# A change to a kernel

A Trainium2 kernel in raw Bass. Each change is traced through the code before it is run; then its result is given, and at the end why.

## The inputs

From the reference program:

~~~python
kernel_name = 'mk_adj_preln_d1_adj_r2_351932'
_drawn_inputs = setup_inputs
def setup_inputs(seed: int=0):
    np.random.seed(seed)
    _w = jnp.asarray
    def _rec_inputs():
        import jax
        import jax.numpy as jnp
        _gk = jax.random.key(seed)
        x = 0.0001732 + 1 * jax.random.normal(jax.random.fold_in(_gk, 1), (5120, 64), jnp.float32)
        _w = (1.0 + jnp.arange(5120, dtype=jnp.float32)) ** (-0.5)
        _w = _w / _w.mean()
        _pij = jnp.clip(0.00078125 * _w[:, None] * _w[None, :], 0.0, 1.0)
        _a = jax.random.uniform(jax.random.fold_in(_gk, 2), (5120, 5120)) < _pij
        _af = _a.astype(jnp.float32)
        _af = _af * jax.random.uniform(jax.random.fold_in(_gk, 3), (5120, 5120), jnp.float32, 0.05, 0.02)
        adj = _af
        return (x, adj)
    x, adj = _rec_inputs()
    def _L0_gnn_setup():
        import jax, jax.numpy as jnp
        import numpy as np
        N_USERS = 2048
        N_ITEMS = 3072
        EMB = 64
        LN_EPS = 1e-05
        key = jax.random.key(seed)
        ks = jax.random.split(key, 10)
        N = N_USERS + N_ITEMS
        ego = jax.random.normal(ks[0], (N, EMB), jnp.float32)
        adj = (jax.random.uniform(ks[1], (N, N), jnp.float32) < 0.01).astype(jnp.float32) * 0.02
        xav = float(np.sqrt(6.0 / (EMB + EMB)))
        W_u = jax.random.uniform(ks[2], (EMB, EMB), jnp.float32, -xav, xav)
        W_i = jax.random.uniform(ks[3], (EMB, EMB), jnp.float32, -xav, xav)
        diag_u = jax.random.uniform(ks[4], (N_USERS,), jnp.float32, 0.99, 1.01)
        diag_i = jax.random.uniform(ks[5], (N_ITEMS,), jnp.float32, 0.99, 1.01)
        par_u = jax.random.uniform(ks[6], (2,), jnp.float32, 0.0, 0.99)
        par_i = jax.random.uniform(ks[7], (2,), jnp.float32, 0.0, 0.99)
        ln_gamma = jnp.ones((EMB,), jnp.float32)
        ln_beta = jnp.zeros((EMB,), jnp.float32)
        return {'ego_embeddings': ego, 'adj': adj, 'W_u': W_u, 'diag_u': diag_u, 'par_u': par_u, 'W_i': W_i, 'diag_i': diag_i, 'par_i': par_i, 'ln_gamma': ln_gamma, 'ln_beta': ln_beta}
    _L0_gnn_all = _L0_gnn_setup()
    _L0_gnn_in = {k: v for k, v in _L0_gnn_all.items() if k in ('W_u', 'diag_u', 'par_u', 'W_i', 'diag_i', 'par_i', 'ln_gamma', 'ln_beta')}
    del _L0_gnn_all
    return {'x': x, 'adj': adj, 'L0_gnn_W_u': _L0_gnn_in['W_u'], 'L0_gnn_diag_u': _L0_gnn_in['diag_u'], 'L0_gnn_par_u': _L0_gnn_in['par_u'], 'L0_gnn_W_i': _L0_gnn_in['W_i'], 'L0_gnn_diag_i': _L0_gnn_in['diag_i'], 'L0_gnn_par_i': _L0_gnn_in['par_i'], 'L0_gnn_ln_gamma': _L0_gnn_in['ln_gamma'], 'L0_gnn_ln_beta': _L0_gnn_in['ln_beta']}
def setup_inputs(seed=0):
    import zlib
    import numpy as np
    out = dict(_drawn_inputs(seed))
    spreads = {'L0_gnn_ln_gamma': (1.0, 0.2), 'L0_gnn_ln_beta': (0.0, 0.1)}
    factors = {'L0_gnn_diag_u': 8.0, 'L0_gnn_W_i': 2.924, 'L0_gnn_diag_i': 8.0}
    for name, (base, spread) in spreads.items():
        noise = np.random.default_rng([zlib.crc32(name.encode()), seed]).standard_normal(out[name].shape)
        drawn = base * np.exp(spread * noise) if base else spread * noise
        out[name] = jnp.asarray(drawn.astype(out[name].dtype))
    for name, factor in factors.items():
        out[name] = (out[name] * factor).astype(out[name].dtype)
    return out
~~~

## The kernel

This version passes the check below. Parts that the changes do not touch are left out, as marked.

~~~python
import itertools
from contextlib import ExitStack
import concourse.bass as bass
from concourse import mybir
P = 128
N = 5120
D = 64
N_USERS = 2048
Q = 32
QUADRANTS = P // Q
ROWS = 1024
GROUPS = N // ROWS
GT = ROWS // P
HALF = GT // 2
WIDE = 256
PANELS = N // WIDE
LAST = PANELS - 1
BLOCKS = WIDE // P
STRIPS = WIDE // Q
TURNED = GROUPS - 1
LOADED = GROUPS - 1
TILES = N // P
USER_GROUPS = N_USERS // ROWS
BANK = 512
WEIGHTS = TILES + 4
GAMMA = WEIGHTS + 2 * P
SMALL = GAMMA + 2 * D + 1
UNITS = ((0, 4), (4, 8), (8, 16), (16, 24), (24, 32), (32, 40))
LATER = len(UNITS)
PAIRED = 4
FIRST_HALF = PAIRED // 2
LAST_HALF = LAST // 2 - 1
ORDER = (0, 1, 4, 2, 3)
EARLY = 2
TURNS = (0, 1, 3, 2)
BEHIND = 2
SUMMED = (4, 3)
FORMS = 4
SUMS = 4 * len(SUMMED)
LEFT = 6
LANES = (((1, 0), (1, 1), (1, 2), (1, 3), (2, 0), (2, 1), (2, 2)),
         ((5, 0), (5, 1), (5, 2), (5, 3), (3, 0), (6, 2), (6, 3)),
         ((6, 0), (6, 1), (4, 0), (4, 1), (4, 2), (4, 3), (2, 3)),
         ((7, 0), (7, 1), (7, 2), (7, 3), (3, 1), (3, 2), (3, 3)))
WARM = 4
SCRATCH = 256
LN_EPS = 1e-5
F32 = mybir.dt.float32
ALU = mybir.AluOpType
ACT = mybir.ActivationFunctionType
AX = mybir.AxisListType
def gnn_layer(nc, x, small, adj_rows, adj_cols, adj_last, out):
    ctx = ExitStack()
    with ctx:
        def sb(name, shape):
            return ctx.enter_context(nc.sbuf_tensor(name, shape, F32))
        def ps(name, shape):
            return ctx.enter_context(nc.psum_tensor(name, shape, F32))
        def sem(name):
            return ctx.enter_context(nc.semaphore(name))
# ... lines 61 to 67 left out
        smalls = sb("smalls", [P, SMALL])
# ... lines 69 to 78 left out
        tokens = sb("tokens", [P, 2, GT, D])
        def in_sums(n):
            return sums[:, n].rearrange("p k c -> p (k c)")
# ... lines 82 to 91 left out
        h_across = natural[:, 1, 0].rearrange("p t c -> p (t c)").rearrange("p (m k q i) -> p m k q i", m=TURNED,
                                                                            k=HALF, q=QUADRANTS)
        t_total = sb("t_total", [Q, STRIPS])
        t_high = sb("t_high", [D, 2 * WIDE])
        t_sum = sb("t_sum", [D, 2 * WIDE])
        other = sb("other", [2 * Q, WIDE])[Q:2 * Q, :]
        sixth = smalls[Q:2 * Q, WEIGHTS:GAMMA]
        t = tokens.rearrange("p a (b u) d -> p a b u d", b=BLOCKS)
        h_acc = ps("h_acc", [P, GROUPS, BANK])
        t_acc = ps("t_acc", [P, 2, BANK])
        x_acc = ps("x_acc", [P, BANK])
        first_v, fifth = (x_acc[Q * lane:Q * (lane + 1), 0:WIDE] for lane in range(2))
        uv = x_acc[Q:2 * Q, WIDE:2 * WIDE]
        s_x = [sem(f"s_x{u}") for u in range(LATER)]
        s_small = sem("s_small")
        s_norm = sem("s_norm")
# ... lines 108 to 131 left out
        s_first = sem("s_first")
        s_strips = sem("s_strips")
        s_forms = sem("s_forms")
        s_sums = sem("s_sums")
        s_sixth = sem("s_sixth")
        s_other = sem("s_other")
        s_e_total = sem("s_e_total")
        s_e_centred = sem("s_e_centred")
        s_u = sem("s_u")
        s_v = sem("s_v")
        s_v_low = sem("s_v_low")
        s_t_left = sem("s_t_left")
        s_t_high = sem("s_t_high")
        s_t_sum = sem("s_t_sum")
        s_t_turned = sem("s_t_turned")
        s_t_total = sem("s_t_total")
        s_t_part = sem("s_t_part")
        s_t = sem("s_t")
        s_loaded_done = sem("s_loaded_done")
        s_strips_done = sem("s_strips_done")
# ... lines 152 to 165 left out
        s_out = sem("s_out")
        def pairs(eng, pair):
            with eng.Fori(FIRST_HALF + 1, LAST_HALF + 1) as half:
                pair(half)
        def firsts(g, m):
            return GROUPS * g + m + 1
        def firsts_pair(half, m):
            return 2 * (GROUPS * half + ORDER.index(m) + 1)
        def sums_done(half, m, n=4):
            return SUMS * (half - FIRST_HALF - 1) + 4 * SUMMED.index(m) + n
        def turned_count(g, m):
            return TURNED * g + (TURNS.index(m) if PAIRED <= g < LAST - 1 else m) + 1
        def block_of(a, m, s):
            return natural[:, a, m, HALF * s:HALF * (s + 1)]
        def sum_of(m, n):
            if m == TURNED:
                return block_of(1, m, 0) if n == 2 else sums[:, (0, 1, None, 2)[n]]
            return sums[:, FORMS - 1 + n]
        def form_of(m, n):
            return forms[:, n, HALF * SUMMED.index(m):HALF * (SUMMED.index(m) + 1)]
        def t_place(a):
            return 0, slice(WIDE * a, WIDE * (a + 1))
        def t_single(g, a):
            return 1 - a if g >= LAST - 1 else a, slice(0, WIDE)
        def firsts_0(g, m):
            if g == 0:
                return (2, 4, 5, 6, 7)[m]
            return (1, 3, 8, 9, 10)[m]
        def part_bank(m):
            return (t_acc[:, 0], t_acc[:, 1], h_acc[:, 0], h_acc[:, 1])[m]
        def out_bank(m):
            return (h_acc[:, 2], h_acc[:, 3], t_acc[:, 0], t_acc[:, 1])[m]
        def last_bank(part):
            return (h_acc[:, 0], h_acc[:, 3])[part][:, 0:WIDE]
        def last_vars(part):
            return (h_acc[:, 1], h_acc[:, 2])[part][:, 0:HALF]
        def last_rows(part):
            return slice(GT * LOADED + HALF * part, GT * LOADED + HALF * (part + 1))
        def columns_of(part):
            return slice(WIDE * part, WIDE * (part + 1))
        def halves(part):
            return slice(HALF * part, HALF * (part + 1))
        def strips_across(half, q):
            return (h_across[:, 2 * half:2 * half + 2, :, q:q + 2].rearrange("p m k q i -> p q (m k) i"),
                    h_acc[:, q:q + 2, 2 * P * half:2 * P * (half + 1)].rearrange("p q (k i) -> p q k i", i=Q))
        def rows_of(m):
            return slice(GT * m, GT * (m + 1))
        def unit(u):
            return slice(*UNITS[u])
        def of(buffer, u):
            lo, hi = UNITS[u]
            return buffer[:, u % 2, 0:hi - lo]
        def unit_bank(u):
            lo, hi = UNITS[u]
            return h_acc[:, u % GROUPS, 0:(hi - lo) * D]
        def centred_of(u):
            lo, hi = UNITS[u]
            at = lo // GT % HALF
            of_two = tokens if at < 2 else centred_late
            return of_two[:, at % 2, lo % GT:lo % GT + hi - lo]
        def by_tile(v):
            return v.unsqueeze(2).to_broadcast([P, v.shape[1], D])
        block = ctx.enter_context(nc.Block())
        @block.sync
        def _(sp):
            def load_x(u):
                sp.dma_start(xs[:, unit(u), :], x[:, unit(u), :]).then_inc(s_x[u], 16)
            def load_natural(g, m):
                sp.dma_start(natural[:, g % 2, m].rearrange("p t c -> p (t c)"),
                             adj_rows[g, m]).then_inc(s_natural[g % 2][m], 16)
            def load_cols(g):
                sp.dma_start(cols[:, g % 2].rearrange("p s b c -> p (s b c)"),
                             adj_cols[g]).then_inc(s_cols[g % 2], 16)
# ... lines 239 to 251 left out
            def refill(g, m):
                if g < 4:
                    sp.wait_ge(s_first, firsts_0(g - 2, m))
                elif g < PAIRED + 2:
                    sp.wait_ge(s_first, firsts(g - 2, m))
                else:
                    sp.wait_ge(s_first, firsts_pair(g // 2 - 1, m))
                if m < TURNED:
                    sp.wait_ge(s_strips, turned_count(g - 2, m))
                load_natural(g, m)
            def refill_cols(g):
                sp.wait_ge(s_loaded_done, g - 1)
                load_cols(g)
            for g in range(2, PAIRED + 2):
# ... lines 266 to 268 left out
                    load_cols(1)
                if g < PAIRED:
                    refill_cols(g)
            for g in range(PAIRED + 2, LAST - 1, 2):
                for a in range(2):
                    for m in range(EARLY):
                        refill(g + a, m)
                for m in (4, 3, 2):
                    for a in range(2):
                        refill(g + a, m)
                for a in range(2):
                    refill_cols(g - 2 + a)
            for m in TURNS:
                refill(LAST - 1, m)
            for a in range(2):
                refill_cols(LAST - 3 + a)
            refill(LAST - 1, TURNED)
            for m in range(GROUPS):
                refill(LAST, m)
            refill_cols(LAST - 1)
            for m in range(TURNED):
                sp.wait_ge(s_first, firsts(LAST - 1, m))
                sp.wait_ge(s_strips, TURNED * (LAST - 1) + m + 1)
                sp.dma_start(natural[:, 0, m].rearrange("p t c -> p (t c)"),
                             adj_last[m]).then_inc(s_natural[0][m], 16)
            sp.wait_ge(s_loaded_done, LAST - 1)
            load_cols(LAST)
            for m in range(TURNED):
                sp.wait_ge(s_o_added, m + 1)
                sp.dma_start(out[:, rows_of(m), :], xs[:, rows_of(m), :]).then_inc(s_out, 16)
            for part in range(2):
                sp.wait_ge(s_o_done, part + 1)
                sp.dma_start(out[:, last_rows(part), :], xs[:, last_rows(part), :]).then_inc(s_out, 16)
            sp.wait_ge(s_out, 16 * (GROUPS + 1))
        @block.gpsimd
        def _(pool):
# ... lines 305 to 368 left out
        def _(act):
# ... lines 370 to 373 left out
            def square(u):
                act.wait_ge(s_centred, u + 1)
                if u >= 2:
                    act.wait_ge(s_var, u - 1)
                nc.scalar.activation(of(squares, u), centred_of(u), ACT.Square).then_inc(s_squares, 1)
            def std(n, tiles=GT):
                act.wait_ge(s_var, n + 1)
                nc.scalar.activation(var[:, n % 2, 0:tiles], var[:, n % 2, 0:tiles], ACT.Sqrt, bias=eps[:],
                                     scale=1.0 / D).then_inc(s_std, 1)
            def positive(u):
                act.wait_ge(s_turned, u + 1)
                if u >= 2:
                    act.wait_ge(s_dhw, u - 1)
                lo, hi = UNITS[u]
                nc.scalar.activation(across[:, u % 2, 0:(hi - lo) * D], unit_bank(u),
                                     ACT.Relu).then_inc(s_positive, 1)
            def layer_input(u):
                act.wait_ge(s_rstd, u + 1)
                for n, k in enumerate(range(*UNITS[u])):
                    last = nc.scalar.activation(h_in[:, k], centred_of(u)[:, n], ACT.Relu,
                                                scale=rstd[:, u % 2, n:n + 1])
                last.then_inc(s_h, 1)
            def keep_t_high(g, place, done):
                bank, columns = place
                act.wait_ge(s_first, done)
                if g > 0:
                    act.wait_ge(s_t_sum, g)
                if g == LAST - 1:
                    act.wait_ge(s_t_part, g)
                nc.scalar.copy(t_high[:, 0:WIDE], t_acc[D:2 * D, bank, columns]).then_inc(s_t_high, 1)
            def spread_t(g, a):
                act.wait_ge(s_t_part, g + 1)
                for q in range(1, QUADRANTS):
                    part = t[Q * q:Q * (q + 1), a]
                    nc.scalar.copy(part[:, :, 0:QUADRANTS - q], t[0:Q, a, :, q:QUADRANTS])
                    last = nc.scalar.copy(part[:, :, QUADRANTS - q:QUADRANTS], t[0:Q, a, :, 0:q])
                last.then_inc(s_t, 1)
            def step(g, a, half):
                keep_t_high(g, t_single(g, a), firsts(g, GROUPS - 1))
                spread_t(g, a)
            def pair(half):
                act.wait_ge(s_first, firsts_pair(half, ORDER[-1]))
                act.wait_ge(s_t_part, 2 * half)
                nc.scalar.copy(t_high[:, 0:WIDE], t_acc[D:2 * D, 0, 0:WIDE]).then_inc(s_t_high, 1)
                nc.scalar.copy(sixth, x_acc[2 * Q:3 * Q, 0:WIDE]).then_inc(s_sixth, 1)
                nc.scalar.copy(other, first_v).then_inc(s_other, 1)
                nc.scalar.copy(t_high[:, WIDE:2 * WIDE], t_acc[D:2 * D, 0, WIDE:2 * WIDE]).then_inc(s_t_high, 1)
                act.wait_ge(s_u, 2 * (half - FIRST_HALF))
                nc.scalar.copy(other, x_acc[3 * Q:4 * Q, 0:WIDE]).then_inc(s_other, 1)
                act.wait_ge(s_v, half - FIRST_HALF)
                nc.scalar.copy(first_v, uv).then_inc(s_v_low, 1)
                for a in range(2):
                    spread_t(2 * half + a, a)
            square(0)
            positive(0)
            square(1)
# ... lines 430 to 447 left out
            std(5)
            layer_input(4)
            layer_input(5)
            for g in range(2):
                keep_t_high(g, t_single(g, g), firsts_0(g, GROUPS - 1))
                spread_t(g, g)
            for g in range(2, PAIRED):
                step(g, g % 2, g // 2)
            for a in range(2):
                keep_t_high(PAIRED + a, t_place(a), firsts_pair(FIRST_HALF, ORDER[-1]))
                spread_t(PAIRED + a, a)
            pairs(act, pair)
            for a in range(2):
                step(LAST - 1 + a, a, LAST // 2)
            def square_out(m):
                n = LATER + m
                act.wait_ge(s_o_turned, m + 1)
                act.wait_ge(s_var, n - 1)
                nc.scalar.activation(squares[:, n % 2], out_bank(m).rearrange("p (k d) -> p k d", d=D),
                                     ACT.Square).then_inc(s_squares, 1)
                std(n)
            act.wait_ge(s_strips_last, 1)
            for half in range(2):
                nc.scalar.copy(*strips_across(half, 0)).then_inc(s_o_low, 1)
            for m in range(TURNED):
                square_out(m)
            act.wait_ge(s_loaded_done, PANELS)
            for part in range(2):
                nc.scalar.activation(across[:, 1, columns_of(part)], h_acc[:, LOADED, columns_of(part)],
# ... lines 477 to 482 left out
        def _(dve):
            def row_sums(u):
                dve.wait_ge(s_x[u], 16)
                nc.vector.tensor_reduce(of(total, u), xs[:, unit(u), :], AX.X, ALU.add).then_inc(s_total, 1)
# ... lines 487 to 496 left out
            def inverse_deviation(n, tiles=GT):
                dve.wait_ge(s_std, n + 1)
                if 2 <= n < LATER:
                    dve.wait_ge(s_h, n - 1)
                nc.vector.reciprocal(rstd[:, n % 2, 0:tiles], var[:, n % 2, 0:tiles]).then_inc(s_rstd, 1)
                dve.wait_ge(s_rstd, n + 1)
                return by_tile(rstd[:, n % 2, 0:tiles])
# ... lines 504 to 513 left out
            def embed(u):
                dve.wait_ge(s_e_part, u + 1)
                dve.wait_ge(s_h, u + 1)
                nc.vector.tensor_tensor(e[:, unit(u), :], e[:, unit(u), :], h_in[:, unit(u), :],
                                        ALU.add).then_inc(s_e, 1)
            def turn_strips(g, a, half, m):
                dve.wait_ge(s_natural[a][m], 16 * (half + 1))
                if isinstance(g, int) and g == 1 and m == 0:
                    dve.wait_ge(s_res_part, GROUPS)
                if not (isinstance(g, int) and g < 2):
                    dve.wait_ge(s_strips_done, g - 1)
                nc.vector.transpose(strips[:, a, :, m].rearrange("p c t i -> p t c i"),
                                    natural[:, a, m].rearrange("p t (c j) -> p t c j", j=Q)).then_inc(s_strips, 1)
            def keep_t(g, a, place):
                dve.wait_ge(s_t_high, g + 1)
                if g > 0:
                    dve.wait_ge(s_t_part, g)
                bank, columns = place
                nc.vector.tensor_tensor(t_sum[:, 0:WIDE], t_acc[0:D, bank, columns], t_high[:, 0:WIDE],
                                        ALU.add).then_inc(s_t_sum, 1)
                dve.wait_ge(s_t_sum, g + 1)
                turn_t(g, a, slice(0, WIDE))
            def turn_t(g, a, columns):
                if not (isinstance(g, int) and g < PAIRED):
                    dve.wait_ge(s_loaded_done, g - 1)
                for d in range(D // Q):
                    last = nc.vector.transpose(t[0:Q, a, :, :, Q * d:Q * (d + 1)],
                                               t_sum[Q * d:Q * (d + 1), columns].rearrange("p (b u j) -> p b u j",
                                                                                           b=BLOCKS, j=Q))
                if not (isinstance(g, int) and g < PAIRED):
                    last.then_inc(s_t_part, 1)
                    return
                last.then_inc(s_t_turned, 1)
                rows = t[0:Q, a].rearrange("p b u d -> p (b u) d")
                dve.wait_ge(s_t_turned, g + 1)
                nc.vector.tensor_reduce(t_total[:], rows, AX.X, ALU.add).then_inc(s_t_total, 1)
                dve.wait_ge(s_t_total, g + 1)
                nc.vector.scalar_tensor_tensor(rows, t_total[:].unsqueeze(2).to_broadcast([Q, STRIPS, D]), -1.0 / D,
                                               rows, ALU.mult, ALU.add).then_inc(s_t_part, 1)
            def centre_e(m):
                nth = ORDER.index(m)
                dve.wait_ge(s_first, firsts(PAIRED - 1, m))
                nc.vector.tensor_reduce(total[:, nth % 2], e[:, rows_of(m), :], AX.X, ALU.add).then_inc(s_e_total, 1)
                dve.wait_ge(s_e_total, nth + 1)
                nc.vector.scalar_tensor_tensor(e[:, rows_of(m), :], by_tile(total[:, nth % 2]), -1.0 / D,
                                               e[:, rows_of(m), :], ALU.mult, ALU.add).then_inc(s_e_centred, 1)
            def keep_t_pair(half):
                low, high = ([t_sum[Q * d:Q * (d + 1), WIDE * a:WIDE * (a + 1)] for a in range(2)] for d in range(2))
                nth = half - FIRST_HALF
                left = LEFT * (half - FIRST_HALF - 1)
                dve.wait_ge(s_t_part, 2 * half)
                dve.wait_ge(s_t_high, 2 * half + 1)
                nc.vector.tensor_tensor(t_sum[:, 0:WIDE], t_acc[0:D, 0, 0:WIDE], t_high[:, 0:WIDE],
                                        ALU.add).then_inc(s_t_sum, 1)
                dve.wait_ge(s_sixth, nth)
                nc.vector.tensor_tensor(uv, uv, sixth, ALU.add).then_inc(s_u, 1)
                dve.wait_ge(s_other, 2 * nth - 1)
                dve.wait_ge(s_t_sum, 2 * half + 1)
                nc.vector.tensor_tensor(low[0], first_v, low[0], ALU.add).then_inc(s_t_left, 1)
                dve.wait_ge(s_u, 2 * nth - 1)
                nc.vector.tensor_tensor(uv, uv, other, ALU.add).then_inc(s_u, 1)
                nc.vector.tensor_tensor(high[0], fifth, high[0], ALU.add).then_inc(s_t_left, 1)
                dve.wait_ge(s_t_high, 2 * half + 2)
                nc.vector.tensor_tensor(t_sum[:, WIDE:2 * WIDE], t_acc[0:D, 0, WIDE:2 * WIDE], t_high[:, WIDE:2 * WIDE],
                                        ALU.add).then_inc(s_t_sum, 1)
                dve.wait_ge(s_u, 2 * nth)
                dve.wait_ge(s_t_left, left + 2)
                nc.vector.tensor_tensor(high[0], uv, high[0], ALU.add).then_inc(s_t_left, 1)
                dve.wait_ge(s_other, 2 * nth)
                nc.vector.tensor_tensor(uv, uv, other, ALU.add).then_inc(s_v, 1)
                dve.wait_ge(s_t_left, left + 3)
                turn_t(2 * half, 0, slice(0, WIDE))
                dve.wait_ge(s_v_low, nth)
                dve.wait_ge(s_t_sum, 2 * half + 2)
                nc.vector.tensor_tensor(low[1], first_v, low[1], ALU.add).then_inc(s_t_left, 1)
                nc.vector.tensor_tensor(high[1], fifth, high[1], ALU.add).then_inc(s_t_left, 1)
                dve.wait_ge(s_v, nth)
                dve.wait_ge(s_t_left, left + 5)
                nc.vector.tensor_tensor(high[1], uv, high[1], ALU.add).then_inc(s_t_left, 1)
                dve.wait_ge(s_t_left, left + 6)
                turn_t(2 * half + 1, 1, slice(WIDE, 2 * WIDE))
            def step(g, a, half):
                for m in range(TURNED):
                    turn_strips(g, a, half, m)
                keep_t(g, a, t_single(g, a))
            def turn_pair(half, t_ready):
                for m in TURNS:
                    turn_strips(2 * half, 0, half, m)
                for m in TURNS[:-BEHIND]:
                    turn_strips(2 * half + 1, 1, half, m)
                t_ready(half)
                for m in TURNS[-BEHIND:]:
                    turn_strips(2 * half + 1, 1, half, m)
            def keep_t_plain(half):
                for a in range(2):
                    keep_t(2 * half + a, a, t_place(a))
            def deviation(u):
                inverse_deviation(u, UNITS[u][1] - UNITS[u][0])
            row_sums(0)
# ... lines 613 to 653 left out
            embed(5)
            turn_strips(0, 0, 0, 1)
            turn_strips(0, 0, 0, 2)
            keep_t(0, 0, t_single(0, 0))
            turn_strips(0, 0, 0, 3)
            for m in range(TURNED):
                turn_strips(1, 1, 0, m)
            keep_t(1, 1, t_single(1, 1))
            for g in range(2, PAIRED):
                step(g, g % 2, g // 2)
            for m in ORDER:
                centre_e(m)
            turn_pair(FIRST_HALF, keep_t_plain)
            pairs(dve, lambda half: turn_pair(half, keep_t_pair))
            for m in range(TURNED):
                turn_strips(LAST - 1, 0, LAST // 2, m)
            keep_t(LAST - 1, 0, t_single(LAST - 1, 0))
            keep_t(LAST, 1, t_single(LAST, 1))
            dve.wait_ge(s_strips_last, 1)
            for half in range(2):
                nc.vector.tensor_copy(*strips_across(half, 2)).then_inc(s_o_high, 1)
            dve.wait_ge(s_norm, 16)
            gamma_rows = gamma_s.unsqueeze(1).to_broadcast([P, GT, D])
            def out_sum(m):
# ... lines 678 to 681 left out
                rows = h_across[:, m].rearrange("p k q i -> p (k q i)")
                nc.vector.tensor_tensor(rows, part_bank(m), rows, ALU.add).then_inc(s_o_sum, 1)
            def out_scale(m):
                turned = out_bank(m).rearrange("p (k d) -> p k d", d=D)
# ... lines 686 to 724 left out
        def _(pe):
# ... lines 726 to 751 left out
            def first(g, a, half, m, ks=range(HALF)):
                if ks[0] == 0:
                    pe.wait_ge(s_natural[a][m], 16 * (half + 1))
                if m == 0 and g >= 2:
                    pe.wait_ge(s_t_sum, g - 2 if g == LAST - 1 else g - 1)
                bank, columns = t_single(g, a)
                for k in ks:
                    for s in range(2):
                        last = nc.tensor.matmul(t_acc[D * s:D * (s + 1), bank, columns], e[:, GT * m + 2 * k + s, :],
                                                natural[:, a, m, HALF * s + k],
                                                start=(m == 0 and k == 0),
                                                stop=(m == GROUPS - 1 and k == HALF - 1))
                if ks[-1] == HALF - 1:
                    last.then_inc(s_first, 1)
            def second_loaded(g, a, half, blocks=range(BLOCKS)):
                if blocks[0] == 0:
                    pe.wait_ge(s_cols[a], 16 * (half + 1))
# ... lines 769 to 774 left out
                                                skip_group_check=True)
                if blocks[-1] == BLOCKS - 1:
                    last.then_inc(s_loaded_done, 1)
            def second_strips(g, a):
                pe.wait_ge(s_strips, TURNED * (g + 1))
                pe.wait_ge(s_t, g + 1)
                for b, u in itertools.product(range(BLOCKS), range(QUADRANTS)):
                    for q in range(QUADRANTS):
                        part = slice(Q * q, Q * (q + 1))
                        c = QUADRANTS * b + (q + u) % QUADRANTS
                        for s in range(2):
                            rows = strips[part, a, c, :, HALF * s:HALF * (s + 1)].rearrange("p m k i -> p m (k i)")
                            last = nc.tensor.matmul(h_acc[D * s:D * (s + 1), q],
                                                    t[part, a, b, u, :], rows,
                                                    start=(isinstance(g, int) and g == 0 and b == 0 and u == 0),
                                                    stop=(isinstance(g, int) and g == LAST and b == BLOCKS - 1
                                                          and u == QUADRANTS - 1),
                                                    skip_group_check=True)
                return last
            def step(g, a, half):
                for m in range(GROUPS):
                    first(g, a, half, m)
                second_loaded(g - 1, 1 - a, half - 1 + a)
                second_strips(g - 1, 1 - a).then_inc(s_strips_done, 1)
            def ready(half, m):
                for a in range(2):
                    pe.wait_ge(s_natural[a][m], 16 * (half + 1))
            def first_plain(half, m):
                ready(half, m)
                if m == ORDER[0]:
                    pe.wait_ge(s_t_sum, 2 * half)
                if isinstance(half, int) and half == FIRST_HALF:
                    pe.wait_ge(s_e_centred, ORDER.index(m) + 1)
                for k in range(HALF):
                    for s, v in itertools.product(range(2), range(D // Q)):
                        lane = slice(D * s + Q * v, D * s + Q * (v + 1))
                        last = nc.tensor.matmul(t_acc[lane, 0].rearrange("p (a w) -> p a w", a=2),
                                                e[:, GT * m + 2 * k + s, Q * v:Q * (v + 1)],
                                                natural[:, :, m, HALF * s + k],
                                                start=(m == ORDER[0] and k == 0), stop=False, skip_group_check=True)
                last.then_inc(s_first, 2)
            def product(m, n, k):
                def tile(s, v):
                    return e[:, GT * m + 2 * k + s, Q * v:Q * (v + 1)]
                if n == 1:
                    return tile(0, 0), block_of(0, m, 0)[:, k]
                if n == 2:
                    return tile(1, 0), block_of(0, m, 1)[:, k]
                if n == 3:
                    return tile(1, 1), sum_of(m, 3)[:, k]
                if n == 4:
                    return form_of(m, 3)[:, k], block_of(1, m, 1)[:, k]
                return form_of(m, n - 5)[:, k], sum_of(m, n - 5)[:, k]
# ... lines 828 to 843 left out
            def first_rest(half):
                first_summed(half, 4)
                first_plain(half, 2)
                first_summed(half, 3)
            def first_early(half):
                for m in range(EARLY):
                    first_plain(half, m)
# ... lines 851 to 859 left out
            def strips_pair(half):
                for a in range(2):
                    second_strips(2 * half + a, a).then_inc(s_strips_done, 1)
            def loaded_pair(half):
                for a in range(2):
                    loaded_quarters(2 * half + a, a, half)
            def last_columns(m, blocks):
                if blocks[0] == 0:
                    last_columns_ready(m)
                for b in blocks:
                    for s in range(2):
                        last = nc.tensor.matmul(part_bank(m)[D * s:D * (s + 1)], t[:, 1, b, 0, :], last_cols[:, m, s, b],
                                                start=(b == 0), stop=(b == BLOCKS - 1))
                if blocks[-1] == BLOCKS - 1:
                    last.then_inc(s_o_part, 1)
# ... lines 875 to 935 left out
            for g in range(2, PAIRED):
                step(g, g % 2, g // 2)
            second_strips(PAIRED - 1, 1).then_inc(s_strips_done, 1)
            for m in ORDER:
                first_plain(FIRST_HALF, m)
# ... lines 941 to 945 left out
                first_rest(half + 1)
                loaded_pair(half)
                first_early(half + 2)
            strips_pair(LAST_HALF - 1)
            first_rest(LAST_HALF)
            loaded_pair(LAST_HALF - 1)
            for m in range(2 * EARLY):
                first(LAST - 1, 0, LAST // 2, m)
            strips_pair(LAST_HALF)
            for m in range(2 * EARLY, GROUPS):
                first(LAST - 1, 0, LAST // 2, m)
            loaded_pair(LAST_HALF)
            for m in range(GROUPS):
                first(LAST, 1, LAST // 2, m)
            second_strips(LAST - 1, 0).then_inc(s_strips_last, 1)
            last_columns(0, range(BLOCKS))
            for m in range(1, TURNED):
# ... lines 963 to 973 left out
def kernel(x, adj, L0_gnn_W_u, L0_gnn_diag_u, L0_gnn_par_u, L0_gnn_W_i, L0_gnn_diag_i, L0_gnn_par_i,
# ... lines 975 to 978 left out
    def tiles(v):
        v = np.asarray(v)
        v = np.moveaxis(v.reshape(GROUPS, 2, HALF, P, *v.shape[1:]), (3, 0, 2, 1), (0, 1, 2, 3))
        return np.ascontiguousarray(v).reshape(P, TILES, *v.shape[4:])
# ... lines 983 to 993 left out
    small[:, GAMMA + 2 * D] = np.tile(np.asarray(L0_gnn_ln_gamma), 2)
    last = np.asarray(adj)[:ROWS * TURNED, WIDE * LAST:].reshape(TURNED, 2, BANK, BLOCKS, P)
# ... lines 996 to 1003 left out
    ins = [nc.dram_tensor(name, a.shape, F32, kind="ExternalInput").ap() for name, a in arrays.items()]
    out = nc.dram_tensor("out", (P, TILES, D), F32, kind="ExternalOutput").ap()
# ... lines 1006 to 1010 left out
~~~

## The check

Each version is built for the chip and then run in the instruction-level simulator with its race detector on. The run must end, and the outputs must be finite and agree with the reference within bounds. A version can fail by a data race, a semaphore race, a deadlock, NaN or inf, wrong values, a read of memory that it has not written, or a refusal by the build. The simulator fills memory that was never written with NaN and refuses most reads of bytes that still belong to an earlier tile. The race detector takes semaphore waits and drains, with what follows from them, as order. Queue order serves between TensorE's matmuls and transposes, except in the row-tile case below; on another engine it does not order a compute instruction's write after an earlier compute instruction's read, whatever the distance. It also counts as data races, when nothing orders them, two engines on one PSUM bank and 32-partition quadrant, reads included; two matmuls from different row tiles of one tiling mode into one bank and quadrant; and two Pool instructions in which different Q7 cores both read or both write the same 16 partitions, the cores being counted from each operand's start partition. A wait on an engine's compute instruction covers its earlier compute instructions. Most reads of SBUF or PSUM bytes last written under another tensor's name are refused, padding included.

## Change 1, to the kernel above

~~~diff
--- before.py
+++ after.py
@@ -29,7 +29,7 @@
 LATER = len(UNITS)
 PAIRED = 4
 FIRST_HALF = PAIRED // 2
-LAST_HALF = LAST // 2 - 1
+LAST_HALF = LAST // 2
 ORDER = (0, 1, 4, 2, 3)
 EARLY = 2
 TURNS = (0, 1, 3, 2)
@@ -37,7 +37,8 @@
 SUMMED = (4, 3)
 FORMS = 4
 SUMS = 4 * len(SUMMED)
-LEFT = 6
+LEFT = 5
+SPLIT = 1
 LANES = (((1, 0), (1, 1), (1, 2), (1, 3), (2, 0), (2, 1), (2, 2)),
          ((5, 0), (5, 1), (5, 2), (5, 3), (3, 0), (6, 2), (6, 3)),
          ((6, 0), (6, 1), (4, 0), (4, 1), (4, 2), (4, 3), (2, 3)),
@@ -92,16 +93,14 @@
         h_across = natural[:, 1, 0].rearrange("p t c -> p (t c)").rearrange("p (m k q i) -> p m k q i", m=TURNED,
                                                                             k=HALF, q=QUADRANTS)
         t_total = sb("t_total", [Q, STRIPS])
-        t_high = sb("t_high", [D, 2 * WIDE])
         t_sum = sb("t_sum", [D, 2 * WIDE])
-        other = sb("other", [2 * Q, WIDE])[Q:2 * Q, :]
-        sixth = smalls[Q:2 * Q, WEIGHTS:GAMMA]
+        uv = smalls[0:Q, WEIGHTS:GAMMA]
         t = tokens.rearrange("p a (b u) d -> p a b u d", b=BLOCKS)
         h_acc = ps("h_acc", [P, GROUPS, BANK])
         t_acc = ps("t_acc", [P, 2, BANK])
         x_acc = ps("x_acc", [P, BANK])
-        first_v, fifth = (x_acc[Q * lane:Q * (lane + 1), 0:WIDE] for lane in range(2))
-        uv = x_acc[Q:2 * Q, WIDE:2 * WIDE]
+        first_v, fifth, sixth, seventh = (x_acc[Q * lane:Q * (lane + 1), 0:WIDE] for lane in range(QUADRANTS))
+        u, sixth_rest, _, v = (x_acc[Q * lane:Q * (lane + 1), WIDE:2 * WIDE] for lane in range(QUADRANTS))
         s_x = [sem(f"s_x{u}") for u in range(LATER)]
         s_small = sem("s_small")
         s_norm = sem("s_norm")
@@ -134,12 +133,10 @@
         s_forms = sem("s_forms")
         s_sums = sem("s_sums")
         s_sixth = sem("s_sixth")
-        s_other = sem("s_other")
         s_e_total = sem("s_e_total")
         s_e_centred = sem("s_e_centred")
         s_u = sem("s_u")
         s_v = sem("s_v")
-        s_v_low = sem("s_v_low")
         s_t_left = sem("s_t_left")
         s_t_high = sem("s_t_high")
         s_t_sum = sem("s_t_sum")
@@ -174,7 +171,7 @@
         def sums_done(half, m, n=4):
             return SUMS * (half - FIRST_HALF - 1) + 4 * SUMMED.index(m) + n
         def turned_count(g, m):
-            return TURNED * g + (TURNS.index(m) if PAIRED <= g < LAST - 1 else m) + 1
+            return TURNED * g + (TURNS.index(m) if g >= PAIRED else m) + 1
         def block_of(a, m, s):
             return natural[:, a, m, HALF * s:HALF * (s + 1)]
         def sum_of(m, n):
@@ -183,10 +180,8 @@
             return sums[:, FORMS - 1 + n]
         def form_of(m, n):
             return forms[:, n, HALF * SUMMED.index(m):HALF * (SUMMED.index(m) + 1)]
-        def t_place(a):
-            return 0, slice(WIDE * a, WIDE * (a + 1))
-        def t_single(g, a):
-            return 1 - a if g >= LAST - 1 else a, slice(0, WIDE)
+        def pair_bank(half):
+            return int(isinstance(half, int) and half == FIRST_HALF)
         def firsts_0(g, m):
             if g == 0:
                 return (2, 4, 5, 6, 7)[m]
@@ -269,7 +264,7 @@
                     load_cols(1)
                 if g < PAIRED:
                     refill_cols(g)
-            for g in range(PAIRED + 2, LAST - 1, 2):
+            for g in range(PAIRED + 2, PANELS, 2):
                 for a in range(2):
                     for m in range(EARLY):
                         refill(g + a, m)
@@ -278,17 +273,10 @@
                         refill(g + a, m)
                 for a in range(2):
                     refill_cols(g - 2 + a)
-            for m in TURNS:
-                refill(LAST - 1, m)
-            for a in range(2):
-                refill_cols(LAST - 3 + a)
-            refill(LAST - 1, TURNED)
-            for m in range(GROUPS):
-                refill(LAST, m)
             refill_cols(LAST - 1)
             for m in range(TURNED):
-                sp.wait_ge(s_first, firsts(LAST - 1, m))
-                sp.wait_ge(s_strips, TURNED * (LAST - 1) + m + 1)
+                sp.wait_ge(s_first, firsts_pair(LAST_HALF, m))
+                sp.wait_ge(s_strips, turned_count(LAST - 1, m))
                 sp.dma_start(natural[:, 0, m].rearrange("p t c -> p (t c)"),
                              adj_last[m]).then_inc(s_natural[0][m], 16)
             sp.wait_ge(s_loaded_done, LAST - 1)
@@ -393,14 +381,14 @@
                     last = nc.scalar.activation(h_in[:, k], centred_of(u)[:, n], ACT.Relu,
                                                 scale=rstd[:, u % 2, n:n + 1])
                 last.then_inc(s_h, 1)
-            def keep_t_high(g, place, done):
-                bank, columns = place
+            def keep_t_high(g, done):
                 act.wait_ge(s_first, done)
                 if g > 0:
-                    act.wait_ge(s_t_sum, g)
-                if g == LAST - 1:
                     act.wait_ge(s_t_part, g)
-                nc.scalar.copy(t_high[:, 0:WIDE], t_acc[D:2 * D, bank, columns]).then_inc(s_t_high, 1)
+                nc.scalar.copy(t_sum[:, 0:WIDE], t_acc[D:2 * D, g % 2, 0:WIDE]).then_inc(s_t_high, 1)
+            def keep_pair_high(half):
+                act.wait_ge(s_t_part, 2 * half)
+                nc.scalar.copy(t_sum[:], t_acc[D:2 * D, pair_bank(half)]).then_inc(s_t_high, 2)
             def spread_t(g, a):
                 act.wait_ge(s_t_part, g + 1)
                 for q in range(1, QUADRANTS):
@@ -408,22 +396,14 @@
                     nc.scalar.copy(part[:, :, 0:QUADRANTS - q], t[0:Q, a, :, q:QUADRANTS])
                     last = nc.scalar.copy(part[:, :, QUADRANTS - q:QUADRANTS], t[0:Q, a, :, 0:q])
                 last.then_inc(s_t, 1)
-            def step(g, a, half):
-                keep_t_high(g, t_single(g, a), firsts(g, GROUPS - 1))
-                spread_t(g, a)
+            def spread_pair(half):
+                for a in range(2):
+                    spread_t(2 * half + a, a)
             def pair(half):
                 act.wait_ge(s_first, firsts_pair(half, ORDER[-1]))
-                act.wait_ge(s_t_part, 2 * half)
-                nc.scalar.copy(t_high[:, 0:WIDE], t_acc[D:2 * D, 0, 0:WIDE]).then_inc(s_t_high, 1)
-                nc.scalar.copy(sixth, x_acc[2 * Q:3 * Q, 0:WIDE]).then_inc(s_sixth, 1)
-                nc.scalar.copy(other, first_v).then_inc(s_other, 1)
-                nc.scalar.copy(t_high[:, WIDE:2 * WIDE], t_acc[D:2 * D, 0, WIDE:2 * WIDE]).then_inc(s_t_high, 1)
-                act.wait_ge(s_u, 2 * (half - FIRST_HALF))
-                nc.scalar.copy(other, x_acc[3 * Q:4 * Q, 0:WIDE]).then_inc(s_other, 1)
-                act.wait_ge(s_v, half - FIRST_HALF)
-                nc.scalar.copy(first_v, uv).then_inc(s_v_low, 1)
-                for a in range(2):
-                    spread_t(2 * half + a, a)
+                nc.scalar.copy(uv, sixth).then_inc(s_sixth, 1)
+                keep_pair_high(half)
+                spread_pair(half)
             square(0)
             positive(0)
             square(1)
@@ -448,17 +428,13 @@
             std(5)
             layer_input(4)
             layer_input(5)
-            for g in range(2):
-                keep_t_high(g, t_single(g, g), firsts_0(g, GROUPS - 1))
-                spread_t(g, g)
-            for g in range(2, PAIRED):
-                step(g, g % 2, g // 2)
-            for a in range(2):
-                keep_t_high(PAIRED + a, t_place(a), firsts_pair(FIRST_HALF, ORDER[-1]))
-                spread_t(PAIRED + a, a)
+            for g in range(PAIRED):
+                keep_t_high(g, firsts_0(g, GROUPS - 1) if g < 2 else firsts(g, GROUPS - 1))
+                spread_t(g, g % 2)
+            act.wait_ge(s_first, firsts_pair(FIRST_HALF, ORDER[-1]))
+            keep_pair_high(FIRST_HALF)
+            spread_pair(FIRST_HALF)
             pairs(act, pair)
-            for a in range(2):
-                step(LAST - 1 + a, a, LAST // 2)
             def square_out(m):
                 n = LATER + m
                 act.wait_ge(s_o_turned, m + 1)
@@ -524,18 +500,21 @@
                     dve.wait_ge(s_strips_done, g - 1)
                 nc.vector.transpose(strips[:, a, :, m].rearrange("p c t i -> p t c i"),
                                     natural[:, a, m].rearrange("p t (c j) -> p t c j", j=Q)).then_inc(s_strips, 1)
-            def keep_t(g, a, place):
+            def keep_t(g, a):
                 dve.wait_ge(s_t_high, g + 1)
-                if g > 0:
-                    dve.wait_ge(s_t_part, g)
-                bank, columns = place
-                nc.vector.tensor_tensor(t_sum[:, 0:WIDE], t_acc[0:D, bank, columns], t_high[:, 0:WIDE],
+                nc.vector.tensor_tensor(t_sum[:, 0:WIDE], t_acc[0:D, a, 0:WIDE], t_sum[:, 0:WIDE],
                                         ALU.add).then_inc(s_t_sum, 1)
                 dve.wait_ge(s_t_sum, g + 1)
                 turn_t(g, a, slice(0, WIDE))
+            def sum_pair(half):
+                dve.wait_ge(s_t_high, 2 * half + 2)
+                nc.vector.tensor_tensor(t_sum[:], t_acc[0:D, pair_bank(half)], t_sum[:], ALU.add).then_inc(s_t_sum, 2)
+                dve.wait_ge(s_t_sum, 2 * half + 2)
             def turn_t(g, a, columns):
                 if not (isinstance(g, int) and g < PAIRED):
                     dve.wait_ge(s_loaded_done, g - 1)
+                if isinstance(g, int) and g == LAST:
+                    dve.wait_ge(s_strips_done, LAST - 1)
                 for d in range(D // Q):
                     last = nc.vector.transpose(t[0:Q, a, :, :, Q * d:Q * (d + 1)],
                                                t_sum[Q * d:Q * (d + 1), columns].rearrange("p (b u j) -> p b u j",
@@ -559,54 +538,47 @@
                                                e[:, rows_of(m), :], ALU.mult, ALU.add).then_inc(s_e_centred, 1)
             def keep_t_pair(half):
                 low, high = ([t_sum[Q * d:Q * (d + 1), WIDE * a:WIDE * (a + 1)] for a in range(2)] for d in range(2))
-                nth = half - FIRST_HALF
+                upper = t_sum[Q:2 * Q, :].rearrange("p (a w) -> p a w", a=2)
                 left = LEFT * (half - FIRST_HALF - 1)
-                dve.wait_ge(s_t_part, 2 * half)
-                dve.wait_ge(s_t_high, 2 * half + 1)
-                nc.vector.tensor_tensor(t_sum[:, 0:WIDE], t_acc[0:D, 0, 0:WIDE], t_high[:, 0:WIDE],
-                                        ALU.add).then_inc(s_t_sum, 1)
-                dve.wait_ge(s_sixth, nth)
-                nc.vector.tensor_tensor(uv, uv, sixth, ALU.add).then_inc(s_u, 1)
-                dve.wait_ge(s_other, 2 * nth - 1)
-                dve.wait_ge(s_t_sum, 2 * half + 1)
+                dve.wait_ge(s_sixth, half - FIRST_HALF)
+                nc.vector.tensor_tensor(uv, sixth_rest, uv, ALU.add).then_inc(s_u, 1)
+                dve.wait_ge(s_u, 2 * (half - FIRST_HALF) - 1)
+                nc.vector.tensor_tensor(u, first_v, uv, ALU.add).then_inc(s_u, 1)
+                sum_pair(half)
                 nc.vector.tensor_tensor(low[0], first_v, low[0], ALU.add).then_inc(s_t_left, 1)
-                dve.wait_ge(s_u, 2 * nth - 1)
-                nc.vector.tensor_tensor(uv, uv, other, ALU.add).then_inc(s_u, 1)
-                nc.vector.tensor_tensor(high[0], fifth, high[0], ALU.add).then_inc(s_t_left, 1)
-                dve.wait_ge(s_t_high, 2 * half + 2)
-                nc.vector.tensor_tensor(t_sum[:, WIDE:2 * WIDE], t_acc[0:D, 0, WIDE:2 * WIDE], t_high[:, WIDE:2 * WIDE],
-                                        ALU.add).then_inc(s_t_sum, 1)
-                dve.wait_ge(s_u, 2 * nth)
+                nc.vector.tensor_tensor(upper, fifth.unsqueeze(1).to_broadcast([Q, 2, WIDE]), upper,
+                                        ALU.add).then_inc(s_t_left, 1)
+                dve.wait_ge(s_u, 2 * (half - FIRST_HALF))
                 dve.wait_ge(s_t_left, left + 2)
-                nc.vector.tensor_tensor(high[0], uv, high[0], ALU.add).then_inc(s_t_left, 1)
-                dve.wait_ge(s_other, 2 * nth)
-                nc.vector.tensor_tensor(uv, uv, other, ALU.add).then_inc(s_v, 1)
+                nc.vector.tensor_tensor(high[0], u, high[0], ALU.add).then_inc(s_t_left, 1)
+                nc.vector.tensor_tensor(uv, seventh, uv, ALU.add).then_inc(s_v, 1)
                 dve.wait_ge(s_t_left, left + 3)
                 turn_t(2 * half, 0, slice(0, WIDE))
-                dve.wait_ge(s_v_low, nth)
-                dve.wait_ge(s_t_sum, 2 * half + 2)
-                nc.vector.tensor_tensor(low[1], first_v, low[1], ALU.add).then_inc(s_t_left, 1)
-                nc.vector.tensor_tensor(high[1], fifth, high[1], ALU.add).then_inc(s_t_left, 1)
-                dve.wait_ge(s_v, nth)
+                dve.wait_ge(s_v, 2 * (half - FIRST_HALF) - 1)
+                nc.vector.tensor_tensor(v, first_v, uv, ALU.add).then_inc(s_v, 1)
+                dve.wait_ge(s_v, 2 * (half - FIRST_HALF))
+                nc.vector.tensor_tensor(low[1], v, low[1], ALU.add).then_inc(s_t_left, 1)
+                nc.vector.tensor_tensor(high[1], v, high[1], ALU.add).then_inc(s_t_left, 1)
                 dve.wait_ge(s_t_left, left + 5)
-                nc.vector.tensor_tensor(high[1], uv, high[1], ALU.add).then_inc(s_t_left, 1)
-                dve.wait_ge(s_t_left, left + 6)
                 turn_t(2 * half + 1, 1, slice(WIDE, 2 * WIDE))
             def step(g, a, half):
                 for m in range(TURNED):
                     turn_strips(g, a, half, m)
-                keep_t(g, a, t_single(g, a))
+                keep_t(g, a)
             def turn_pair(half, t_ready):
-                for m in TURNS:
-                    turn_strips(2 * half, 0, half, m)
+                turn_first(half)
                 for m in TURNS[:-BEHIND]:
                     turn_strips(2 * half + 1, 1, half, m)
                 t_ready(half)
                 for m in TURNS[-BEHIND:]:
                     turn_strips(2 * half + 1, 1, half, m)
+            def turn_first(half):
+                for m in TURNS:
+                    turn_strips(2 * half, 0, half, m)
             def keep_t_plain(half):
+                sum_pair(half)
                 for a in range(2):
-                    keep_t(2 * half + a, a, t_place(a))
+                    turn_t(2 * half + a, a, slice(WIDE * a, WIDE * (a + 1)))
             def deviation(u):
                 inverse_deviation(u, UNITS[u][1] - UNITS[u][0])
             row_sums(0)
@@ -654,21 +626,20 @@
             embed(5)
             turn_strips(0, 0, 0, 1)
             turn_strips(0, 0, 0, 2)
-            keep_t(0, 0, t_single(0, 0))
+            keep_t(0, 0)
             turn_strips(0, 0, 0, 3)
             for m in range(TURNED):
                 turn_strips(1, 1, 0, m)
-            keep_t(1, 1, t_single(1, 1))
+            keep_t(1, 1)
             for g in range(2, PAIRED):
                 step(g, g % 2, g // 2)
             for m in ORDER:
                 centre_e(m)
             turn_pair(FIRST_HALF, keep_t_plain)
-            pairs(dve, lambda half: turn_pair(half, keep_t_pair))
-            for m in range(TURNED):
-                turn_strips(LAST - 1, 0, LAST // 2, m)
-            keep_t(LAST - 1, 0, t_single(LAST - 1, 0))
-            keep_t(LAST, 1, t_single(LAST, 1))
+            with dve.Fori(FIRST_HALF + 1, LAST_HALF) as half:
+                turn_pair(half, keep_t_pair)
+            turn_first(LAST_HALF)
+            keep_t_pair(LAST_HALF)
             dve.wait_ge(s_strips_last, 1)
             for half in range(2):
                 nc.vector.tensor_copy(*strips_across(half, 2)).then_inc(s_o_high, 1)
@@ -753,11 +724,10 @@
                 if ks[0] == 0:
                     pe.wait_ge(s_natural[a][m], 16 * (half + 1))
                 if m == 0 and g >= 2:
-                    pe.wait_ge(s_t_sum, g - 2 if g == LAST - 1 else g - 1)
-                bank, columns = t_single(g, a)
+                    pe.wait_ge(s_t_sum, g - 1)
                 for k in ks:
                     for s in range(2):
-                        last = nc.tensor.matmul(t_acc[D * s:D * (s + 1), bank, columns], e[:, GT * m + 2 * k + s, :],
+                        last = nc.tensor.matmul(t_acc[D * s:D * (s + 1), a, 0:WIDE], e[:, GT * m + 2 * k + s, :],
                                                 natural[:, a, m, HALF * s + k],
                                                 start=(m == 0 and k == 0),
                                                 stop=(m == GROUPS - 1 and k == HALF - 1))
@@ -775,10 +745,10 @@
                                                 skip_group_check=True)
                 if blocks[-1] == BLOCKS - 1:
                     last.then_inc(s_loaded_done, 1)
-            def second_strips(g, a):
+            def second_strips(g, a, blocks=range(BLOCKS)):
                 pe.wait_ge(s_strips, TURNED * (g + 1))
                 pe.wait_ge(s_t, g + 1)
-                for b, u in itertools.product(range(BLOCKS), range(QUADRANTS)):
+                for b, u in itertools.product(blocks, range(QUADRANTS)):
                     for q in range(QUADRANTS):
                         part = slice(Q * q, Q * (q + 1))
                         c = QUADRANTS * b + (q + u) % QUADRANTS
@@ -801,14 +771,16 @@
                     pe.wait_ge(s_natural[a][m], 16 * (half + 1))
             def first_plain(half, m):
                 ready(half, m)
-                if m == ORDER[0]:
+                if m == ORDER[0] and isinstance(half, int):
+                    pe.wait_ge(s_t_sum, PAIRED - (half != FIRST_HALF))
+                if m == ORDER[0] and not isinstance(half, int):
                     pe.wait_ge(s_t_sum, 2 * half)
                 if isinstance(half, int) and half == FIRST_HALF:
                     pe.wait_ge(s_e_centred, ORDER.index(m) + 1)
                 for k in range(HALF):
                     for s, v in itertools.product(range(2), range(D // Q)):
                         lane = slice(D * s + Q * v, D * s + Q * (v + 1))
-                        last = nc.tensor.matmul(t_acc[lane, 0].rearrange("p (a w) -> p a w", a=2),
+                        last = nc.tensor.matmul(t_acc[lane, pair_bank(half)].rearrange("p (a w) -> p a w", a=2),
                                                 e[:, GT * m + 2 * k + s, Q * v:Q * (v + 1)],
                                                 natural[:, :, m, HALF * s + k],
                                                 start=(m == ORDER[0] and k == 0), stop=False, skip_group_check=True)
@@ -946,17 +918,11 @@
                 first_rest(half + 1)
                 loaded_pair(half)
                 first_early(half + 2)
-            strips_pair(LAST_HALF - 1)
+            second_strips(LAST - 3, 0).then_inc(s_strips_done, 1)
+            second_strips(LAST - 2, 1, range(SPLIT))
             first_rest(LAST_HALF)
             loaded_pair(LAST_HALF - 1)
-            for m in range(2 * EARLY):
-                first(LAST - 1, 0, LAST // 2, m)
-            strips_pair(LAST_HALF)
-            for m in range(2 * EARLY, GROUPS):
-                first(LAST - 1, 0, LAST // 2, m)
-            loaded_pair(LAST_HALF)
-            for m in range(GROUPS):
-                first(LAST, 1, LAST // 2, m)
+            second_strips(LAST - 2, 1, range(SPLIT, BLOCKS)).then_inc(s_strips_done, 1)
             second_strips(LAST - 1, 0).then_inc(s_strips_last, 1)
             last_columns(0, range(BLOCKS))
             for m in range(1, TURNED):
~~~

### Trace

1. Diff, in order.
 - Constants: `LAST_HALF` 8→9, `LEFT` 6→5, `SPLIT = 1`.
 - Buffers: `t_high` and `other` go. `uv` becomes SBUF `smalls[0:Q, WEIGHTS:GAMMA]`. `u`, `sixth_rest` and `v` are quadrants 0, 1 and 3 of `x_acc`, upper columns. `s_other` and `s_v_low` go.
 - `turned_count` changes for g≥18. `pair_bank` is 1 only for half 2.
 - sync: one refill loop reaches panel 19, and the `adj_last` waits change.
 - ACT: high rows go straight into `t_sum`, and a pair is one copy with increment 2.
 - DVE: `sum_pair`, a new `keep_t_pair`, an extra wait in `turn_t(19)`, and pair 9 unrolled.
 - PE: `first` uses bank `a`, `first_plain` gets new waits and a bank, and the tail becomes pair 9 with `second_strips(17)` split.

2. Counts. PANELS=20 and LAST=19. `pairs` on ACT runs halves 3..9. DVE runs `Fori(3, 9)`, so 3..8, then 9 by hand. The heading of PE's loop is left out. Its old tail began with `strips_pair(7)` after `first_early(half + 2)` had to reach 8, so its bound follows `LAST_HALF`. It now covers 2..7 and the tail starts at panel 16, which agrees with `second_strips(LAST - 3, 0)`. `s_first` ends at 20+8·10=100, and `firsts_pair(9,3)`=2·(45+5)=100.

3. sync. For g=18, `refill(18+a, m)` waits `firsts_pair(8, m)` and `turned_count(16+a, m)`, the latter in TURNS order, as DVE turns them. Slot loads number 10 each, so `s_natural` is 160 and `ready(9)` asks 160. `adj_last` adds 16 for 176, as before. Its waits are 92, 94, 98, 100 for m=0,1,2,3 and `turned_count(18, m)`=73,74,76,75. Does Pool still read `natural[0][3]` then? PE needs Pool's sums before the count of 100, though the wait in `first_summed` is left out. `refill_cols` runs 16, 17, 18 in turn on `s_loaded_done` 15, 16, 17, as before.

4. Is `t_sum` overwritten early by ACT? `keep_t_high(g)` waits `s_t_part, g`. `keep_pair_high` waits `s_t_part, 2 * half`, which follows the transposes that read `t_sum`. For panels below 4, that increment comes from an op after `dve.wait_ge(s_t_turned, g + 1)`. DVE then adds only after `s_t_high`: g+1, or 2·half+2 with both increments delivered by one copy. Closed.

5. t_acc banks. Panels 0..3 alternate 0,1,0,1. Pair 2 goes to bank 1 after `s_t_sum` 4, so panel 3 is summed. Pair 3, if issued with a plain int, goes to bank 0 after `s_t_sum` 3, so panel 2 is summed. ACT's read of that bank precedes the sum through `s_t_high`. Pair 4 comes through the loop as an expression and waits 8=2·4, which only `sum_pair(3)` reaches. Pair 9 waits 18, from `sum_pair(8)`. `first_rest(9)` passes an int 9, where `pair_bank` gives 0, the same bank as its early part. ACT and DVE read rows 64..127 and 0..63 of one bank in sequence. No conflict.

6. `keep_t_pair` arithmetic. The old code gave low0+=P1, high0+=P5+u, low1+=v, high1+=P5+v, with u=P1+P6 and v=u+P7. The new code makes `uv`=P6, `u`=P1+uv, adds P5 to both halves of `upper`, high0+=u, `uv`+=P7, `v`=P1+uv, low1+=v and high1+=v. The results are the same. `s_t_left` rises five times, matching `LEFT = 5`.

7. Its ordering, half 3. `s_sixth` 1 comes before `uv` is rewritten, and `s_u` 1 before `u` reads it. `s_u` 2 comes before `high[0]` reads `u`, and that wait also finishes the read of `uv` before `seventh` is added in. `s_v` 1 comes before `v`, and `s_v` 2 before `low[1]`. `left + 2` covers `upper`, `left + 3` precedes `turn_t(6)`, and `left + 5` precedes `turn_t(7)`. At half 9 the numbers are `s_u` 13/14, `s_v` 13/14 and left=30.

8. Does ACT's `nc.scalar.copy(uv, sixth)` land on DVE's earlier use? It is issued before the pair's own `s_t_part` wait. `spread_t(2*half-1, 1)` has already waited `s_t_part` 2·half, and that increment follows DVE's reads of `uv`. For half 3 the bytes are weight rows 0..31. The old scratch was rows 32..63 of the same columns; PE's use of these is in `weights`, left out. The first-pair results that ACT has waited for come from matmuls issued after the layer input.

9. Operand rules. Every add takes one PSUM and one SBUF tensor, inside the one-PSUM-input limit the Trainium skill gives under "PSUM — Partial Sum Buffer". `high[0]` (SBUF 32) with `u` (PSUM 0), and `uv` (SBUF 0) with `seventh` (PSUM 96), differ in start quadrant across memories. "VectorE: DVE Perf Modes" restricts two SBUF inputs only, so there is no such instruction. All PSUM writes are fp32, and the widest operand is one 2 KiB bank.

10. `x_acc` against PE. `first_summed` is left out. In the old version the last reads of the previous pair must have been covered before it. The fifth increment of `s_t_left` is now on the last `x_acc` reader, since `high[1]` reads `v` and earlier readers are covered by it. The new `u` and `v` lie in columns and quadrants that the seven-product mapping seems not to use; `place_of` is unseen. ACT's read of quadrant 2 is finished, through `s_sixth`, before DVE touches the bank.

11. PE tail. Is there a cycle?
 - `second_strips(16)` needs `s_strips` 68 and `s_t` 17, giving `s_strips_done` 17, which frees `turn_first(9)`.
 - Block 0 of panel 17 needs 72 and 18, from DVE's pair 8.
 - `first_rest(9)` follows, then `loaded_pair(8)` gives `s_loaded_done` 17, 18.
 - `turn_t(18)` needs 17. `turn_t(19)` needs 18 and also `s_strips_done` 18, which the second block of panel 17 gives, and that waits on nothing new.
 - `second_strips(18)` needs `s_strips` 76 and `s_t` 19, neither of which needs panel 19's turn.
 No cycle.

12. Does panel 19's turn overwrite `t[:, 1]` while block 1 of panel 17 reads it? Panel 19 has no `turn_strips` wait, but `dve.wait_ge(s_strips_done, LAST - 1)` closes it. ACT's spread follows through `s_t_part`. For slot 0, `turn_first` has waited 17.

13. Afterwards, `h_across` reuses `natural[:, 1, 0]` behind `s_strips_last`. PE's reads of it in early pair 9 precede that signal, and panel 19 is not turned. `last_columns(0)` writes t_acc bank 0. It reads panel 19's `t`, so its ready wait (left out) has to follow `s_t` 20, after both reads of that bank. The split changes only which products are added when, and `start` stays at g==0. Row tile q still writes bank q alone.

14. Weighing. No printed line gives a fault. The riskiest new access is the late rewrite of `t[0:Q, 1]` for panel 19, closed by the added `s_strips_done` wait. Next is `uv` shared by ACT and DVE, closed by `s_t_part` in the preceding spread. The residual risk is in the unseen guards of `first_summed`. The forecast is a pass.

Verdict before the run: it passes the check (chance of passing: 87 in 100).

### Result

The version passed the check. It also gave the right result on a Trainium2 chip.

## Why change 1 passed

A near version failed with a data race:

~~~text
RaceCondition: Single-core race (core 0)
WRITE(tokens) without proper synchronization with prior op READ(tokens) which is PE instruction #2266, but this WRITE is only synchronized with PE instructions through #2264.
Prior Instruction I-2334 :  PE Matmult out=[dt.float32@h_acc_set+163840:[[2560, 64], [1, 512]]] in=[dt.float32@strips_set+12416:[[16384, 32], [256, 4], [1, 128]], dt.float32@tokens_set+768:[[1024, 32], [1, 64]]] start_tensor_calc=False stop_tensor_calc=False tile_size=(32, 64) tile_position=(0, 64) 
[cut]
~~~

From that version to this one:

~~~diff
--- before.py
+++ after.py
@@ -514,4 +514,6 @@
                 if not (isinstance(g, int) and g < PAIRED):
                     dve.wait_ge(s_loaded_done, g - 1)
+                if isinstance(g, int) and g == LAST:
+                    dve.wait_ge(s_strips_done, LAST - 1)
                 for d in range(D // Q):
                     last = nc.vector.transpose(t[0:Q, a, :, :, Q * d:Q * (d + 1)],
~~~

The weakest place is the end of pair 9. `turn_t(2 * half + 1, 1, ...)` for panel 19 rewrites `t[0:Q, 1]`, which still holds panel 17. Earlier odd panels pass `turn_strips` first, whose `s_strips_done, g - 1` wait covers the last strip products from that slot. Panel 19 has no `turn_strips`, and `turn_first(LAST_HALF)` waits only for 17, which is panel 16.

The remaining guard, `dve.wait_ge(s_loaded_done, g - 1)`, reaches 18 at the end of `loaded_pair(LAST_HALF - 1)`. That covers block 0 of panel 17, issued earlier. Block 1, `second_strips(LAST - 2, 1, range(SPLIT, BLOCKS))`, comes after it.

The added wait for `s_strips_done` 18 is signalled by that very call. ACT's spread follows through `s_t_part`.

Without it, the message names a read at `tokens_set+768`: 512 (slot 1) + 256 (block 1, u=0), with output at partition 64 of `h_acc`, so s=1. DVE is ordered only through PE #2264, likely the last loaded product, and #2266 is two later. The writer is not named; it is likely panel 19's first transpose.

The rule, from the check's text and the message, is that a wait covers PE instructions up to the signalling one and none after it.

The trace in hindsight. The forecast was right. Step 12 decided it, with step 11 showing that the added wait makes no cycle: the call that signals `s_strips_done` 18 itself waits only for `s_strips` 72 and `s_t` 18, and the printed calls before it in PE's queue show no need of panel 19's turn. The recounts agree: 92, 94, 98, 100; 73, 74, 76, 75; 13/14; left 30; 18 from `sum_pair(8)`.

Steps 2, 3, 8, 10 and 13 leaned on left-out lines: PE's loop heading, `first_summed`, `weights`, `place_of` and `last_columns_ready`. The pass settles those doubts for the simulator, and the chip run gave the right result.

To carry over. When a consumer is split and part of it moved behind another signalled block, check that the next writer of its buffer waits for the last part's own signal or a later one of the same engine, above all in a final iteration that skips the step whose wait used to cover it.
